# A change to a kernel

A Trainium2 kernel in raw Bass. Each change is traced through the code before it is run; then its result is given, and at the end why.

## The inputs

The reference program's inputs, by name, type and shape:

~~~text
x: float32 [32, 64, 512]
ctx_768: float32 [32, 512, 384]
mask_BxS2_bf1: bool [32, 512]
L0_xattn_Wq: float32 [512, 512]
L0_xattn_Wk: float32 [384, 512]
L0_xattn_Wv: float32 [384, 512]
L0_xattn_Wo: float32 [512, 512]
L0_attn_wq: float32 [512, 512]
L0_attn_wk: float32 [512, 512]
L0_attn_wv: float32 [512, 512]
L0_attn_wo: float32 [512, 512]
L0_ffn_w_router: float32 [512]
L0_ffn_W1: float32 [512, 2048]
L0_ffn_b1: float32 [2048]
L0_ffn_W2: float32 [2048, 512]
L0_ffn_b2: float32 [512]
~~~

## The kernel

This version passes the check below. Parts that the changes do not touch are left out, as marked.

~~~python
from contextlib import ExitStack
import numpy as np
import concourse.bass as bass
from concourse import mybir
F32 = mybir.dt.float32
F32R = mybir.dt.float32r
U8 = mybir.dt.uint8
ALU = mybir.AluOpType
ACT = mybir.ActivationFunctionType
AX_X = mybir.AxisListType.X
P = 128
HEADS = 16
BIG = 1.0e30
LN_EPS = 1e-5
class Map:
    def __init__(self, nc, start):
        self.nc, self.at = nc, (start + 63) // 64 * 64
    def __call__(self, name, shape, dt):
        size = 1 if dt == U8 else 4
        for n in shape[1:]:
            size *= n
        t = self.nc.alloc_sbuf_tensor_at(name, shape, dt, offset=self.at)
        self.at += (size + 63) // 64 * 64
        return t
def perceiver_layer(nc, x, ctxT, mask, wq, wk, wv, wo, aq, ak, av, ao, router, w1, b1, w2, b2,
                    cos_tab, sin_tab, causal, same_in, before_in, fold_in, slot_in, out):
    B, SQ, D = x.shape
    _, C, SK = ctxT.shape
    HD = D // HEADS
    DT, CT, KT = D // P, C // P, SK // P
    G = B * SQ // P
    BPG = P // SQ
    CH = 4
# ... lines 34 to 39 left out
    with stack:
        def sem(name):
            return stack.enter_context(nc.semaphore(name))
        s_stood = sem("stood")
        def settle(eng):
            eng.sem_inc(s_stood, 1)
        psum = stack.enter_context(nc.psum_tensor("psum", [P, 8, 512], F32))
        bank = [psum[:, i, :] for i in range(8)]
        def at_least(eng, sem, value):
            if not isinstance(value, int) or value > 0:
                eng.wait_ge(sem, value)
        always = Map(nc, nc.sbuf_base)
        tok = always("tok", [P, G, D], F32)
        ident = always("ident", [P, P], F32)
# ... lines 54 to 66 left out
        wo_at = m.at
# ... lines 68 to 100 left out
        PT_end = m.at
# ... lines 102 to 122 left out
        s_mx, s_ex, s_ri, s_pn = sem("p2_mx"), sem("p2_ex"), sem("p2_ri"), sem("p2_pn")
        s_Pt, s_KVe = sem("p2_Pt"), sem("p2_KVe")
# ... lines 125 to 127 left out
        PRODUCTS = 3
        HALVES = 2
        GPT = BPG * HALVES
        GROUPS = G * GPT
        SLOTS = 4 * GROUPS
        ITEMS = 4 * GROUPS
# ... lines 134 to 140 left out
        def pe_item(pe, g, q, m, parts=range(CT)):
# ... lines 142 to 174 left out
        def pe_values(pe, g, q, first, place=PV_bank):
# ... lines 176 to 190 left out
        def pe_turn(pe, g, q, r, first=False):
            i = GPT * g + q
            pe.wait_ge(s_pn, 4 * i + r + 1)
            if not (first and q == 0 and r == 0):
                pe.wait_ge(s_Pt, 4 * i + r)
            for kt in range(KT):
                ins = pe.transpose(T_bank[:, kt * P:(kt + 1) * P], prob[:, r, kt * P:(kt + 1) * P], ident[:])
            ins.then_inc(s_T, 1)
        def pe_outputs(pe, g, place=Wo_bank):
# ... lines 200 to 206 left out
        def pe_group(pe, g, q, first=False, fill=None, filled=None):
# ... lines 208 to 235 left out
        def act_turn(act, g, q, r, first=False):
# ... lines 237 to 240 left out
            act.activation(PT[:, r, :, :].rearrange("p k n -> p (k n)"), T_bank, ACT.Copy).then_inc(s_Pt, 1)
# ... lines 242 to 245 left out
        def act_outputs(act, g, q, first=False, place=PV_bank):
            i = GPT * g + q
            act.wait_ge(s_PV, i)
            if q == 1 and not first:
# ... lines 250 to 256 stand in the diff
                act_outputs(act, g, q, first)
            act_norm(act, g, q, 0)
            act_exp(act, g, q, 2)
            if fill:
                fill()
            act_norm(act, g, q, 1)
            if turn_sooner:
                act_turn(act, g, q, 0, first)
                act_exp(act, g, q, 3)
            else:
                act_exp(act, g, q, 3)
                act_turn(act, g, q, 0, first)
            act_norm(act, g, q, 2)
# ... lines 270 to 275 stand in the diff
            if r == 0:
                dve.wait_ge(s_S, i + 1)
                if q % HALVES == 0:
                    dve.wait_ge(s_mb, BPG * g + b + 1)
                settle(dve)
            dve.tensor_tensor_reduce(prob[:, r, :], S_bank[r], mbias[:, b, :], 1.0,
                                     3.0e38, ALU.add, ALU.min, nmx[:, r:r + 1]).then_inc(s_mx, 1)
        def dve_inverse(dve, g, q, r):
            dve.wait_ge(s_ex, 4 * (GPT * g + q) + r + 1)
            dve.reciprocal(rinv[:, r:r + 1], rsum[:, r:r + 1]).then_inc(s_ri, 1)
        def dve_outputs(dve, g, q, place=PV_bank):
            dve.wait_ge(s_Oh, GPT * g + q)
            dve.tensor_tensor(outputs_part(OT_l, q), place[:, 0:2 * SQ].rearrange("p (c n) -> p c n", c=2),
                              outputs_part(OT_h, q).bitcast(F32), ALU.subtract).then_inc(s_Ol, 1)
# ... lines 290 to 292 left out
        def dve_add(dve, g, place=Wo_bank):
# ... lines 294 to 297 left out
        def dve_group(dve, g, q, first=False, fill=None):
# ... lines 299 to 334 left out
        def layer_norm(act, t):
            act.wait_ge(s3_cu, 1 if isinstance(t, int) and t < G - 2 else 2)
            act.activation(xn3[:], tok[:, bass.ds(t, 1), :].rearrange("p a n -> p (a n)"), ACT.Identity,
                           bias=sh3[:, bass.ds(t, 1)], scale=rs3[:, bass.ds(t, 1)]).then_inc(s3_xn, 1)
        def dve_slot(dve, g, j, first=False, last=False, tail=False, fill=None):
# ... lines 340 to 433 left out
        def pool_tile(pool, g, first=False, last=False):
# ... lines 435 to 444 left out
        qw_h = m("aq_h", [P, DT, D], F32R)
        qw_r = Map(nc, m.at)("aq_r", [P, DT, D], F32)
        qw_l = m("aq_l", [P, DT, D], F32R)
# ... lines 448 to 460 stand in the diff
        s3_st, s3_ag, s3_mv = sem("p3_st"), sem("p3_ag"), sem("p3_mv")
# ... lines 462 to 602 left out
            def transpose(c, k):
                pe.wait_ge(s_xn, CH * (c + 1))
                if c >= 1:
                    pe.wait_ge(s_lo, DT * (c - 1) + k + 1)
                for t in range(CH):
                    ins = pe.transpose(bank[k][:, t * P:(t + 1) * P], xn[:, t, k * P:(k + 1) * P], ident[:])
                ins.then_inc(s_tr, 1)
# ... lines 610 to 659 left out
            pe.wait_ge(s_qe, DT * NCH)
# ... lines 661 to 670 stand in the diff
        def pool_cross(pool):
            tiles(pool, lambda g, first, last: pool_tile(pool, g, first, last))
            pool.wait_ge(s3_w[1], 16)
            pool_split(pool, kw_h, kw_l, kw_r)
            pool.wait_ge(s_KV, ITEMS - 8)
# ... lines 676 to 682 left out
        def pe_cross(pe):
            def first_tokens():
                pe.wait_ge(s_Pt, SLOTS - 8)
                pe_x(pe, 0, T_bank)
            def tile(g, first, last):
                for q in range(GPT - 1 if last else GPT):
                    if last and q == GPT - 2:
                        pe_group(pe, g, q, first, fill=first_tokens, filled=(s3_xl, 1))
                    else:
                        pe_group(pe, g, q, first)
            pe_item(pe, 0, -1, 2)
# ... lines 694 to 727 stand in the diff
                        act.activation(warm, epsb[:], ACT.Exp)
# ... lines 729 to 739 stand in the diff
                dve_x(dve, 0, 0, T_bank)
            def tile(g, first, last):
                for q in range(GPT - 1 if last else GPT):
                    fill = None
                    if last and q == 1:
                        fill = lambda: shifts(dve, slice(0, G - 2), 1)
                    if last and q == 2:
                        fill = first_tokens
                    dve_group(dve, g, q, first, fill)
            dve.sem_inc(s_x1, 1)
            for m in range(4):
# ... lines 751 to 774 stand in the diff
        KEEP = SQ // 2
# ... lines 776 to 781 left out
        same, before, fold = m("same", [P, P], F32), m("before", [P, SQ], F32), m("fold", [P, SQ], F32)
# ... lines 783 to 792 left out
        kw_l = m("ak_l", [P, DT, D], F32R)
        vw_h = m("av_h", [P, DT, D], F32R)
        vw_r = Map(nc, m.at)("av_r", [P, DT, D], F32)
# ... lines 796 to 820 stand in the diff
        s3_PV, s3_oa, s3_od, s3_Wo, s3_x = sem("p3_PV"), sem("p3_oa"), sem("p3_od"), sem("p3_Wo"), sem("p3_x")
        def has(t):
            return not isinstance(t, int) or 0 <= t < G
        def one_tile(t):
            return tok[:, bass.ds(t, 1), :].rearrange("p a n -> p (a n)")
        def project(pe, b, y_h, y_l, w_h, w_l, parts=range(DT)):
            for k in parts:
                for i, (y, w) in enumerate(((y_h, w_h), (y_h, w_l), (y_l, w_h))):
# ... lines 829 to 842 stand in the diff
                ins = pe.transpose(place[:, k * P:(k + 1) * P], xn3[:, k * P:(k + 1) * P], ident[:])
            ins.then_inc(s3_XT, 1)
        def output_projection(pe, buf, place=bank[2], parts=range(DT)):
            for n in parts:
                for i, (o, w) in enumerate(((o_h, ow_h), (o_h, ow_l), (o_l, ow_h))):
# ... lines 848 to 861 stand in the diff
                ins = pe.transpose(bank[h][:, r * P:(r + 1) * P],
                                   sm[:, buf, r, h, :, :].rearrange("p b k -> p (b k)"), ident[:])
            return ins
        def values(pe, buf, first_bank=0):
            for n in range(DT):
                for r in range(4):
                    for b in range(BPG):
                        rows, h = slice(b * SQ, (b + 1) * SQ), n * P + r * HD
                        ins = pe.matmul(bank[first_bank + b][head_rows(r), n * SQ:(n + 1) * SQ], v_s[rows, buf, h:h + HD],
# ... lines 871 to 949 stand in the diff
            src = psum[:, first_bank:first_bank + BPG, 0:DT * SQ].rearrange("p b (n q) -> p b n q", n=DT)
# ... lines 951 to 979 stand in the diff
                act.wait_ge(s3_w[3], 16)
                act.wait_ge(s_Wo, G)
                copy(ow_h[:], ow_r[:]).then_inc(s3_wa, 1)
# ... lines 983 to 985 left out
            if has(t - 1):
                at_least(act, s3_PV, t - 1)
                for h in range(2):
                    act.wait_ge(s3_PT, 2 * t - 1 + h)
                    copy(p_place(h), bank[h]).then_inc(s3_pa, 1)
# ... lines 991 to 993 left out
            if isinstance(t, int) and t == G - 2:
                act.wait_ge(s3_K, G)
                act_normalize(act, 1, (0, 1))
            if has(t - 1):
                at_least(act, s3_Wo, t - 2)
                act.wait_ge(s3_PV, t)
                src, high, _ = o_block(1 - par)
# ... lines 1001 to 1008 stand in the diff
                act.activation(s_, s_, ACT.Exp).then_inc(s3_ex, 1)
            if isinstance(t, int) and t == G - 4:
# ... lines 1011 to 1026 stand in the diff
            dve.bn_stats(st1[:], one_tile(t)).then_inc(s4_st, 1)
            dve.wait_ge(s4_st, t + 1)
            settle(dve)
# ... lines 1030 to 1032 left out
        def last_stats(dve, t):
            dve.wait_ge(s3_x, t + 1)
# ... lines 1035 to 1041 left out
        def dve_deviations(dve, tiles, done):
            dve.wait_ge(s4_sd, done + 1)
            dve.reciprocal(rs3[:, tiles], rs3[:, tiles]).then_inc(s4_rs, 1)
            dve.wait_ge(s4_rs, done + 1)
# ... lines 1046 to 1056 stand in the diff
                                            in1=cmask[:].rearrange("p (a u) k -> p a (u k)", a=1)
                                            .broadcast_to([P, 4, 4 * SQ]), op0=ALU.mult, op1=ALU.add)
        def dve_o(dve, tile, buf, first_bank=0):
# ... lines 1060 to 1071 stand in the diff
                dve.wait_ge(s3_wa, 1)
                dve.tensor_tensor(ow_l[:], ow_r[:], ow_h[:].bitcast(F32), ALU.subtract).then_inc(s3_wd, 1)
            if has(t + 1):
# ... lines 1075 to 1077 left out
                        dve_dot(dve, n)
                if isinstance(t, int) and t == G - 2:
# ... lines 1080 to 1089 stand in the diff
                dve_mask(dve, par).then_inc(s3_ms, 1)
                dve.wait_ge(s3_ms, t + 1)
                at_least(dve, s3_su, t)
                dve.tensor_reduce(mx3[:], sm[:, par].rearrange("p n l b k -> p (n l b) k"), AX_X,
                                  ALU.max).then_inc(s3_mx, 1)
            if has(t - 1):
                dve_o(dve, t - 1, 1 - par)
            if isinstance(t, int) and t == G - 4:
                dve_deviations(dve, FIRST, 0)
# ... lines 1099 to 1106 stand in the diff
            elif isinstance(t, int) and t == G - 2:
# ... lines 1108 to 1111 left out
            if has(t):
                dve.wait_ge(s3_ex, t + 1)
                dve.tensor_reduce(rc3[:, 0, :], sm[:, par].rearrange("p n l b k -> p (n l b) k"), AX_X,
                                  ALU.add).then_inc(s3_sm, 1)
# ... lines 1116 to 1134 stand in the diff
                settle(pool)
                pool.tensor_tensor(s_, s_, mx3[:].rearrange("p (u a) -> p u a", a=1).broadcast_to([P, HEADS, SQ]),
                                   ALU.subtract).then_inc(s3_su, 1)
                pool.wait_ge(s3_rc, t + 1)
                settle(pool)
                pool.tensor_tensor(s_, s_, rc3[:, 1, :].rearrange("p (u a) -> p u a", a=1)
# ... lines 1141 to 1152 stand in the diff
        m = Map(nc, wo_at)
# ... lines 1154 to 1161 left out
        y_h, y_l = Map(nc, slot_at(0))("y_h", [P, 4, D], F32R), Map(nc, slot_at(1))("y_l", [P, 4, D], F32R)
        xs_l = m("xs_l", [P, DT, ST * P], F32R)
        DEEP = 4
        w_h, w_l = m("w_h", [P, DEEP, 2, D], F32R), m("w_l", [P, DEEP, 2, D], F32R)
# ... lines 1166 to 1189 left out
        s4_oh, s4_G, s4_T = sem("p4_oh"), sem("p4_G"), sem("p4_T")
# ... lines 1191 to 1220 left out
        def split_low(pool, n, e):
            pool.wait_ge(s5_wh, n + 1)
            settle(pool)
            pool.tensor_tensor(w_l[:, e], w_r[e][:], w_h[:, e].bitcast(F32), ALU.subtract).then_inc(s5_wl, 1)
# ... lines 1225 to 1292 left out
        def pe_spread(pe, c):
            pe.wait_ge(s4_dg, c + 1)
            if c >= 2:
                pe.wait_ge(s4_oc, 2)
                pe.wait_ge(s4_gl, 2 * c)
            pe.matmul(bank4(c, 0)[:, 0:CH * SQ], same[:], dg[c % 2][:].rearrange("p a n -> p (a n)"),
                      start=True, stop=True).then_inc(s4_R, 1)
        def pe_gather(pe, c, h):
            pe.wait_ge(s4_oh, CH * c + 2 * h + 2)
            if c >= 2:
                pe.wait_ge(s4_gl, 2 * c)
                pe.wait_ge(s4_oc, c)
            for k in range(DT):
                for e in range(2):
                    mine = slice(e * BPG * KEEP, (e + 1) * BPG * KEEP)
                    for r in range(2):
                        ins = pe.matmul(bank4(c, 1 + h)[r * P // 2:(r + 1) * P // 2, k * P + mine.start:k * P + mine.stop],
                                        xn4[:, SLOT_OF[c], 2 * h + e, k * P + r * P // 2:k * P + (r + 1) * P // 2],
                                        oh[:, c % 2, 2 * h + e, mine], start=True, stop=True,
                                        tile_position=(0, r * P // 2))
            ins.then_inc(s4_G, 1)
        def pe_transpose(pe, c):
            pe.wait_ge(s4_oh, CH * c + CH)
            if c >= 2:
                pe.wait_ge(s4_gl, 2 * c + 1)
            for t in range(CH):
                ins = pe.transpose(bank4(c, 3)[:, t * P:(t + 1) * P], oh[:, c % 2, t, :], ident[:])
            ins.then_inc(s4_T, 1)
        LAST = G - 1
        PAR = LAST % 2
        first_hidden = bank[4]
        def hidden_part(pe, place, e, cols):
            there = slice(cols.start % (4 * P), cols.start % (4 * P) + cols.stop - cols.start)
            for k in range(DT):
                for i, (w, y) in enumerate(((w_h, xs_h), (w_l, xs_h), (w_h, xs_l))):
                    ins = pe.matmul(place[:, there], w[:, e, 0, k * P:(k + 1) * P], y[:, k, cols],
# ... lines 1329 to 1362 stand in the diff
            for h in range(2):
                probabilities(pe, PAR, h).then_inc(s3_PT, 1)
            pe.wait_ge(s3_x, LAST - 1)
# ... lines 1366 to 1370 left out
            values(pe, PAR).then_inc(s3_PV, 1)
# ... lines 1372 to 1374 left out
            pe.wait_ge(s3_x, LAST)
            pe.wait_ge(s3_od, G)
# ... lines 1377 to 1390 stand in the diff
            act.wait_ge(s3_su, G)
            last = sm[:, PAR].rearrange("p a b c d -> p (a b c d)")
            act.activation(last, last, ACT.Exp).then_inc(s3_ex, 1)
            act.wait_ge(s3_PV, LAST)
            src, high, _ = o_block(1 - PAR)
            copy(high, src).then_inc(s3_oa, 1)
# ... lines 1397 to 1450 left out
        with nc.Block() as block:
# ... lines 1452 to 1480 left out
            def _(pool):
# ... lines 1482 to 1488 stand in the diff
                    t = tok[:, bass.ds(n, 1), :].rearrange("p a n -> p (a n)")
                    pool.tensor_tensor(t, t, xn4_rows[:, bass.ds(row, 1), :].rearrange("p a n -> p (a n)"),
                                       ALU.add).then_inc(s4_tk, 1)
                def split(f, n, e, q):
                    if isinstance(n, int) and n == 0:
# ... lines 1494 to 1499 stand in the diff
                        pool.wait_ge(s4_xn, CH * (2 * q + 2))
                    split_low(pool, n, e)
# ... lines 1502 to 1505 left out
                def finish(q):
                    if q < SC - 1:
                        return
                    for t in range(TPC * q, TPC * (q + 1)):
                        if by_act(t):
                            pool.wait_ge(s5_u, updated(t))
                            pool.tensor_tensor(tok[:, t, :], tok[:, t, :], hid[:, t % 2, :], ALU.add).then_inc(s5_xp, 1)
# ... lines 1513 to 1679 left out
def constants(queries, hd, theta=10000.0):
    freq = np.float32(1.0) / np.float32(theta) ** (np.arange(0, hd, 2, dtype=np.float32) / np.float32(hd))
    ang = np.arange(queries, dtype=np.float32)[:, None] * freq[None, :]
    cos = np.repeat(np.cos(ang), 2, axis=1)
    sin = np.stack([-np.sin(ang), np.sin(ang)], axis=-1).reshape(queries, hd)
    seen = np.tril(np.ones((queries, queries), bool))
    token, batch = np.arange(P), np.arange(P) // queries
# ... lines 1687 to 1693 stand in the diff
            "fold": (np.arange(queries)[None, :] == token[:, None] % queries).astype(np.float32),
            "slot": np.stack([np.where(x, slot % keep, -1) for x in mine], axis=1).astype(np.float32)}
# ... lines 1696 to 1722 left out
~~~

## The check

Each version is built for the chip and then run in the instruction-level simulator with its race detector on. The run must end, and the outputs must be finite and agree with the reference within bounds. A version can fail by a data race, a semaphore race, a deadlock, NaN or inf, wrong values, a read of memory that it has not written, or a refusal by the build. The simulator fills memory that was never written with NaN and refuses most reads of bytes that still belong to an earlier tile.

## Change 1, to the kernel above

~~~diff
--- before.py
+++ after.py
@@ -250,7 +250,7 @@
                 act.wait_ge(s_Wo, g)
             act.activation(outputs_part(OT_h, q), place[:, 0:2 * SQ].rearrange("p (c n) -> p c n", c=2),
                            ACT.Copy).then_inc(s_Oh, 1)
-        def act_group(act, g, q, first=False, fill=None, turn_sooner=False):
+        def act_group(act, g, q, first=False, fill=None, turn_sooner=False, between_turns=None):
             act_exp(act, g, q, 0)
             act_exp(act, g, q, 1)
             if not (first and q == 0):
@@ -270,6 +270,8 @@
             act_turn(act, g, q, 1)
             act_norm(act, g, q, 3)
             act_turn(act, g, q, 2)
+            if between_turns:
+                between_turns()
             act_turn(act, g, q, 3)
         def dve_max(dve, g, q, r):
             i, b = GPT * g + q, q // HALVES
@@ -448,13 +450,13 @@
         kw_h_at = m.at
         kw_h = m("ak_h", [P, DT, D], F32R)
         kw_r = Map(nc, ctx_end)("ak_r", [P, DT, D], F32)
-        rope = m("rope", [P, 2, HD], F32)
+        rope = m("rope", [P, 2, SQ], F32)
         cmask = m("cmask", [P, 4, SQ], F32)
         masks_end = m.at
         xn3 = m("xn3", [P, D], F32)
         assert m.at <= ctx_end
         m = Map(nc, ctx_end)
-        x3_h, x3_l = m("x3_h", [P, 2, DT, P], F32R), m("x3_l", [P, 2, DT, P], F32R)
+        x3a_h, x3a_l = m("x3a_h", [P, 2, DT, P], F32R), m("x3a_l", [P, 2, DT, P], F32R)
         s3_w = [sem(f"p3_w{i}") for i in range(4)]
         s3_c = sem("p3_const")
         s3_wp, s3_wa, s3_wd = sem("p3_wp"), sem("p3_wa"), sem("p3_wd")
@@ -661,10 +663,10 @@
         def sp_cross(sp):
             tiles(sp, lambda g, first, last: sp_tile(sp, g, first, last))
             sp.wait_ge(s_cx, 2 * B)
+            sp.dma_start(rope[:, 0, :], cos_tab).then_inc(s3_c, 16)
+            sp.dma_start(rope[:, 1, :], sin_tab).then_inc(s3_c, 16)
             for i in range(BPG):
                 rows = slice(i * SQ, (i + 1) * SQ)
-                sp.dma_start(rope[rows, 0, :], cos_tab).then_inc(s3_c, 16)
-                sp.dma_start(rope[rows, 1, :], sin_tab).then_inc(s3_c, 16)
                 sp.dma_start(cmask[rows, :, :], causal.rearrange("q (a k) -> q a k", a=1).broadcast_to([SQ, 4, SQ])).then_inc(s3_c, 16)
             sp.wait_ge(s_S, GROUPS)
             sp.dma_start(ow_r[:], ao.rearrange("(t p) n -> p t n", p=P)).then_inc(s3_w[3], 16)
@@ -694,34 +696,47 @@
             pe_item(pe, 0, -1, 3)
             tiles(pe, tile)
             END = G - 1, GPT - 1
+            pe.wait_ge(s_KVe, ITEMS - 1)
+            pe_x(pe, 1, bank[2])
             pe_scores(pe, *END, False)
             pe_values(pe, *END, False)
             pe.wait_ge(s3_wp, 4 * DT)
+            pe.wait_ge(s3_xl, 2)
+            project_pair(pe, bank[2], 0, qw_h, qw_l, (0, 1)).then_inc(s3_Q, 1)
+            pe_turn(pe, *END, 0)
             pe.wait_ge(s_KVe, ITEMS)
-            project(pe, bank[2], x3_h[:, 0], x3_l[:, 0], qw_h, qw_l).then_inc(s3_Q, 1)
-            pe_turn(pe, *END, 0)
-            project(pe, bank[3], x3_h[:, 0], x3_l[:, 0], kw_h, kw_l, (0, 1))
+            project_pair(pe, bank[3], 0, qw_h, qw_l, (2, 3)).then_inc(s3_K, 1)
             pe_turn(pe, *END, 1)
-            project(pe, bank[3], x3_h[:, 0], x3_l[:, 0], kw_h, kw_l, (2, 3)).then_inc(s3_K, 1)
+            pe.wait_ge(s3_rq, 2)
+            project_pair(pe, bank[2], 0, kw_h, kw_l, (0, 1)).then_inc(s3_Q, 1)
             pe_turn(pe, *END, 2)
+            pe.wait_ge(s_mx, SLOTS)
+            pe_x(pe, 2, bank[5])
+            pe.wait_ge(s3_rk, 2)
+            project_pair(pe, bank[3], 0, kw_h, kw_l, (2,))
+            pe_turn(pe, *END, 3)
+            project_pair(pe, bank[3], 0, kw_h, kw_l, (3,)).then_inc(s3_K, 1)
+            pe_x(pe, 3, bank[7])
             pe.wait_ge(s3_wp, 6 * DT)
             pe.wait_ge(s_Ol, GROUPS - 1)
-            project(pe, bank[1], x3_h[:, 0], x3_l[:, 0], vw_h, vw_l, (0, 1))
-            pe_turn(pe, *END, 3)
-            project(pe, bank[1], x3_h[:, 0], x3_l[:, 0], vw_h, vw_l, (2,))
-            pe.wait_ge(s_mx, SLOTS)
-            pe_x(pe, 1, bank[5])
+            project_values(pe, bank[1], 0).then_inc(s3_V, 1)
             pe_values(pe, G, 0, False, bank[4])
-            project(pe, bank[1], x3_h[:, 0], x3_l[:, 0], vw_h, vw_l, (3,)).then_inc(s3_V, 1)
             pe_outputs(pe, G, bank[6])
         def act_cross(act):
             def first_tokens():
                 act.wait_ge(s3_wp, 2 * DT)
                 act_x(act, 0, 0, T_bank)
+            def second_tokens():
+                act.wait_ge(s3_XT, 1)
+                layer_norm(act, 1)
+            def third_tokens():
+                act_x(act, 2, 2, bank[5])
+                layer_norm(act, 3)
             def tile(g, first, last):
                 for q in range(GPT - 1 if last else GPT):
                     act_group(act, g, q, first, fill=first_tokens if last and q == GPT - 2 else None,
-                              turn_sooner=last and q == 1)
+                              turn_sooner=last and q == 1,
+                              between_turns=second_tokens if last and q == GPT - 2 else None)
                     if last and q == 0:
                         act.wait_ge(s3_mv, G - 2)
                         act.activation(rs3[:, 0:G - 2], mv3[:, 0:G - 2, 1], ACT.Sqrt, bias=epsb[:]).then_inc(s3_sd, 1)
@@ -729,11 +744,11 @@
                     if last and q == 1:
                         act.wait_ge(s_cx, 2 * B)
                         layer_norm(act, 0)
-                    if last and q == 2:
-                        layer_norm(act, 1)
             tiles(act, tile)
-            act_group(act, G - 1, GPT - 1, turn_sooner=True)
-            act_x(act, 1, 1, bank[5])
+            act_x(act, 1, 1, bank[2])
+            layer_norm(act, 2)
+            act_group(act, G - 1, GPT - 1, turn_sooner=True, between_turns=third_tokens)
+            act_x(act, 3, 3, bank[7])
             act_outputs(act, G, 0, place=bank[4])
         def dve_cross(dve):
             def first_tokens():
@@ -751,24 +766,22 @@
                 dve_item(dve, 0, -1, m)
             tiles(dve, tile)
             END = G - 1, GPT - 1
+            dve_x(dve, 1, 1, bank[2])
             for r in range(3):
                 dve_max(dve, *END, r)
             dve_inverse(dve, *END, 0)
             dve_max(dve, *END, 3)
             dve_inverse(dve, *END, 1)
             dve_outputs(dve, *END)
-            dve.wait_ge(s3_c, 16 * 3 * BPG)
-            dve.wait_ge(s3_Q, 1)
-            rotate_cos(dve, bank[2], s3_ak, 0).then_inc(s3_rq, 1)
             dve_inverse(dve, *END, 2)
-            rotate_sin(dve, bank[2], 0)
-            rotate_sin(dve, bank[2], 1).then_inc(s3_rq, 1)
             dve_inverse(dve, *END, 3)
-            dve.wait_ge(s3_K, 1)
-            rotate_cos(dve, bank[3], s3_aq, 1).then_inc(s3_rk, 1)
-            rotate_sin(dve, bank[3], 0)
-            rotate_sin(dve, bank[3], 1).then_inc(s3_rk, 1)
-            dve_x(dve, 1, 1, bank[5])
+            dve.wait_ge(s3_c, 16 * (2 + BPG))
+            rotate_low(dve, -2)
+            rotate_high(dve, -2)
+            rotate_low(dve, -1)
+            dve_x(dve, 2, 2, bank[5])
+            rotate_high(dve, -1)
+            dve_x(dve, 3, 3, bank[7])
             dve_outputs(dve, G, 0, bank[4])
             dve_add(dve, G, bank[6])
             dve_stats(dve, G)
@@ -796,25 +809,30 @@
         vw_l = m("av_l", [P, DT, D], F32R)
         ow_r = m("ao_r", [P, DT, D], F32)
         assert m.at <= PT_end, (m.at, PT_end)
-        k_T = Map(nc, m.at + 2 * 1024)("k_T", [P, DT, P], F32)
+        other = Map(nc, m.at + 4 * 1024)
+        qT1, kT1 = other("qT1", [P, DT, 2, P], F32), other("kT1", [P, DT, 2, P], F32)
+        assert other.at <= PT_end - 16 * 1024
         sm = Map(nc, PT_end - 16 * 1024)("sm", [P, 2, DT, 2, BPG, SQ], F32)
         v_s = Map(nc, PT_end - 8 * 1024)("v", [P, 2, D], F32)
         m = Map(nc, PT_end)
         r_cos = m("r_cos", [P, D], F32)
-        q_r, k_r = m("q_r", [P, D], F32), m("k_r", [P, D], F32)
+        m = Map(nc, m.at + 4 * 1024)
         mx3, rc3 = m("mx3", [P, HEADS], F32), m("rc3", [P, 2, HEADS], F32)
         o_h, o_l = m("o_h", [P, 2, DT, BPG, SQ], F32R), m("o_l", [P, 2, DT, BPG, SQ], F32R)
         assert m.at <= ctx_at, (m.at, ctx_at)
         m = Map(nc, base)
         r_sin = m("r_sin", [P, D], F32)
-        q_T = m("q_T", [P, DT, P], F32)
         pT = m("pT", [P, 2, 4, 2, SQ], F32)
+        m = Map(nc, wo_at - 16 * 1024)
+        qT0, kT0 = m("qT0", [P, DT, 2, P], F32), m("kT0", [P, DT, 2, P], F32)
+        x3b_h, x3b_l = m("x3b_h", [P, 2, DT, P], F32R), m("x3b_l", [P, 2, DT, P], F32R)
         assert m.at <= wo_at
+        q_T, k_T = (qT0, qT1), (kT0, kT1)
+        x3_h, x3_l = (x3a_h, x3b_h), (x3a_l, x3b_l)
         s3_XT, s3_xh, s3_xl = sem("p3_XT"), sem("p3_xh"), sem("p3_xl")
-        s3_Q, s3_K, s3_V, s3_Tq, s3_Tk = sem("p3_Q"), sem("p3_K"), sem("p3_V"), sem("p3_Tq"), sem("p3_Tk")
+        s3_Q, s3_K, s3_V = sem("p3_Q"), sem("p3_K"), sem("p3_V")
         s3_rq, s3_rk, s3_aq, s3_ak = sem("p3_rq"), sem("p3_rk"), sem("p3_aq"), sem("p3_ak")
-        s3_v = sem("p3_v")
-        s3_qa, s3_kT = sem("p3_qa"), sem("p3_kT")
+        s3_v, s3_am = sem("p3_v"), sem("p3_am")
         s3_S, s3_ms, s3_mx, s3_su, s3_ex = sem("p3_S"), sem("p3_ms"), sem("p3_mx"), sem("p3_su"), sem("p3_ex")
         s3_sm, s3_rc, s3_pn = sem("p3_sum"), sem("p3_rc"), sem("p3_pn")
         s3_PT, s3_pa = sem("p3_PT"), sem("p3_pa")
@@ -829,14 +847,18 @@
                     ins = pe.matmul(b, y[:, k, :], w[:, k, :], start=(k == 0 and i == 0),
                                     stop=(k == DT - 1 and i == PRODUCTS - 1))
             return ins
-        def project_low_last(pe, b, y_h, y_l, w_h, w_l, low):
-            for k in range(DT):
-                pe.matmul(b, y_h[:, k, :], w_h[:, k, :], start=(k == 0), stop=False)
-                pe.matmul(b, y_h[:, k, :], w_l[:, k, :], start=False, stop=False)
-            pe.wait_ge(s3_xl, low)
-            for k in range(DT):
-                ins = pe.matmul(b, y_l[:, k, :], w_h[:, k, :], start=False, stop=(k == DT - 1))
+        def project_pair(pe, b, pair, w_h, w_l, blocks):
+            y_h, y_l = x3_h[pair], x3_l[pair]
+            for j in blocks:
+                out = b[:, j % 2 * 2 * P:(j % 2 + 1) * 2 * P].rearrange("p (t n) -> p t n", t=2)
+                for k in range(DT):
+                    for i, (w, y) in enumerate(((w_h, y_h), (w_l, y_h), (w_h, y_l))):
+                        ins = pe.matmul(out, w[:, k, j * P:(j + 1) * P], y[:, :, k, :], start=(k == 0 and i == 0),
+                                        stop=(k == DT - 1 and i == PRODUCTS - 1))
             return ins
+        def project_values(pe, b, ph):
+            pair, e = ph // 2 % 2, ph % 2
+            return project(pe, b, x3_h[pair][:, e], x3_l[pair][:, e], vw_h, vw_l)
         def pe_x(pe, t, place):
             pe.wait_ge(s3_xn, t + 1)
             for k in range(DT):
@@ -848,14 +870,15 @@
                     ins = pe.matmul(place, o[:, buf, n, :, :].rearrange("p b q -> p (b q)"), w[:, n, :],
                                     start=(n == 0 and i == 0), stop=(n == DT - 1 and i == PRODUCTS - 1))
             return ins
-        def scores(pe):
+        def scores(pe, ph):
+            pair, e = ph // 2 % 2, ph % 2
             for n in range(DT):
                 for b in range(BPG):
                     q, c = slice(b * SQ, (b + 1) * SQ), (n // 2 * BPG + b) * SQ
                     for r in range(4):
                         ins = pe.matmul(bank[4 + r][n % 2 * SQ:(n % 2 + 1) * SQ, c:c + SQ],
-                                        q_T[head_rows(r), n, q], k_T[head_rows(r), n, q], start=True, stop=True,
-                                        tile_position=(r * HD, n % 2 * SQ))
+                                        q_T[pair][head_rows(r), n, e, q], k_T[pair][head_rows(r), n, e, q],
+                                        start=True, stop=True, tile_position=(r * HD, n % 2 * SQ))
             return ins
         def probabilities(pe, buf, h):
             for r in range(4):
@@ -871,79 +894,57 @@
                                         pT[rows, n // 2, r, n % 2, :], start=True, stop=True,
                                         tile_position=(b * SQ, r * HD))
             return ins
-        def x_bank(t):
-            if isinstance(t, int) and t == 2:
-                return bank[0]
-            return bank[2] if isinstance(t, int) and t < 4 else bank[3]
-        def v_bank(t):
-            return bank[3] if isinstance(t, int) and t == 2 else bank[1]
-        def pe3(pe, t, par):
-            nxt = 1 - par
-            first_keys = range(DT) if isinstance(t, int) and t == 1 else (0, 1)
-            if isinstance(t, int) and t == 1:
-                pe.wait_ge(s3_xh, t + 2)
-                project_low_last(pe, bank[2], x3_h[:, nxt, :, :], x3_l[:, nxt, :, :], qw_h, qw_l,
-                                 t + 2).then_inc(s3_Q, 1)
-            elif has(t + 1):
-                pe.wait_ge(s3_xl, t + 2)
-                project(pe, bank[2], x3_h[:, nxt, :, :], x3_l[:, nxt, :, :], qw_h, qw_l).then_inc(s3_Q, 1)
+        def units(t):
+            return has(t + 2)
+        def pe3(pe, t, ph):
+            par, nxt, pair = ph % 2, 1 - ph % 2, 1 - ph // 2
+            w_h, w_l = (kw_h, kw_l) if par else (qw_h, qw_l)
+            if units(t):
+                pe.wait_ge(s3_xl, min(t + 4, G) if isinstance(t, int) else t + 4)
+                pe.wait_ge(s3_rq, 2 * t + 4)
+                at_least(pe, s3_x, t - 2)
+                project_pair(pe, bank[2], pair, w_h, w_l, (0, 1)).then_inc(s3_Q, 1)
+                pe.wait_ge(s3_rk, 2 * t + 4)
+                project_pair(pe, bank[3], pair, w_h, w_l, (2,))
             if isinstance(t, int) and t == G - 2:
+                pe.wait_ge(s3_rk, 2 * G)
+                project_values(pe, bank[3], ph + 1).then_inc(s3_V, 1)
                 pe.wait_ge(s3_ms, G - 2)
                 pe_spread(pe, 0)
-            if has(t):
-                pe.wait_ge(s3_aq, t + 1)
-                at_least(pe, s3_od, t - 1)
-                for n in range(DT):
-                    ins = pe.transpose(bank[0][:, n * P:(n + 1) * P], q_r[:, n * P:(n + 1) * P], ident[:])
-                ins.then_inc(s3_Tq, 1)
-                pe.wait_ge(s3_ak, t + 1)
-                pe.wait_ge(s3_v, t + 1)
-                for n in range(DT):
-                    ins = pe.transpose(bank[1][:, n * P:(n + 1) * P], k_r[:, n * P:(n + 1) * P], ident[:])
-                ins.then_inc(s3_Tk, 1)
-            if has(t + 1):
-                ins = project(pe, bank[3], x3_h[:, nxt, :, :], x3_l[:, nxt, :, :], kw_h, kw_l, first_keys)
-                if len(first_keys) == DT:
-                    ins.then_inc(s3_K, 1)
             if has(t - 1):
                 pe.wait_ge(s3_pn, t)
-                pe.wait_ge(s3_qa, t + 1)
-                pe.wait_ge(s3_kT, t + 1)
+                at_least(pe, s3_od, t - 1)
+                pe.wait_ge(s3_v, t + 1)
                 for h in range(2):
                     probabilities(pe, nxt, h).then_inc(s3_PT, 1)
-            if has(t + 1) and len(first_keys) < DT:
-                project(pe, bank[3], x3_h[:, nxt, :, :], x3_l[:, nxt, :, :], kw_h, kw_l, (2, 3)).then_inc(s3_K, 1)
+            if units(t):
+                project_pair(pe, bank[3], pair, w_h, w_l, (3,)).then_inc(s3_K, 1)
             if has(t):
-                pe.wait_ge(s3_kT, t + 1)
-                pe.wait_ge(s3_qa, t + 1)
+                pe.wait_ge(s3_aq, t + 2)
+                pe.wait_ge(s3_ak, t + 2)
                 at_least(pe, s3_ms, t)
                 if isinstance(t, int) and t == 0:
                     pe.wait_ge(s_x1, G + 1)
                 if isinstance(t, int) and t == G - 2:
                     pe.wait_ge(s4_eq, 2 * CH)
-                scores(pe).then_inc(s3_S, 1)
+                scores(pe, ph).then_inc(s3_S, 1)
             if has(t - 1):
                 pe.wait_ge(s3_pa, 2 * t)
                 settle(pe)
                 values(pe, nxt).then_inc(s3_PV, 1)
             if has(t - 2):
-                pe.wait_ge(s3_rq, 2 * t + 4)
+                pe.wait_ge(s3_rq, min(2 * t + 6, 2 * G) if isinstance(t, int) else 2 * t + 6)
                 if isinstance(t, int) and t == 2:
                     pe.wait_ge(s3_wd, 1)
                 pe.wait_ge(s3_od, t - 1)
                 output_projection(pe, par).then_inc(s3_Wo, 1)
-            if has(t + 2):
-                if isinstance(t, int) and t < 2:
-                    pe.wait_ge(s3_rq, 2 * t + 4)
-                else:
-                    pe.wait_ge(s3_rk, 2 * t + 4)
-                pe_x(pe, t + 2, x_bank(t + 2))
+            if has(t + 4):
+                pe.wait_ge(s3_rk, 2 * t + 6)
+                pe_x(pe, t + 4, bank[3])
             if has(t + 1) and not (isinstance(t, int) and t == G - 2):
-                if v_bank(t + 1) is bank[1]:
-                    at_least(pe, s3_od, t)
-                else:
-                    pe.wait_ge(s3_rk, 2 * t + 4)
-                project(pe, v_bank(t + 1), x3_h[:, nxt, :, :], x3_l[:, nxt, :, :], vw_h, vw_l).then_inc(s3_V, 1)
+                at_least(pe, s3_od, t)
+                pe.wait_ge(s3_v, t + 1)
+                project_values(pe, bank[1], ph + 1).then_inc(s3_V, 1)
         def head_rows(r):
             return slice(r * HD, (r + 1) * HD)
         def o_block(buf, first_bank=0):
@@ -951,29 +952,26 @@
             return src, o_h[:, buf].rearrange("p n b q -> p b n q"), o_l[:, buf].rearrange("p n b q -> p b n q")
         def p_place(h):
             return pT[:, h].rearrange("p r c q -> p (r c q)")
-        def act_x(act, t, par, place):
+        def x_part(x, ph):
+            return x[ph // 2 % 2][:, ph % 2].rearrange("p n c -> p (n c)")
+        def act_x(act, t, ph, place):
             act.wait_ge(s3_XT, t + 1)
-            at_least(act, s3_V, t - 1)
-            act.activation(x3_h[:, par].rearrange("p n c -> p (n c)"), place, ACT.Copy).then_inc(s3_xh, 1)
-        def act3(act, t, par):
+            at_least(act, s3_V, t - 3)
+            act.activation(x_part(x3_h, ph), place, ACT.Copy).then_inc(s3_xh, 1)
+        def act3(act, t, ph):
+            par = ph % 2
             copy = lambda o, i: act.activation(o, i, ACT.Copy)
             if has(t):
                 act.wait_ge(s3_V, t + 1)
                 at_least(act, s3_PV, t - 1)
-                copy(v_s[:, par, :], v_bank(t)).then_inc(s3_v, 1)
+                copy(v_s[:, par, :], bank[1]).then_inc(s3_v, 1)
             if isinstance(t, int) and t == G - 2:
                 split_high(act, 0, 0)
-            if has(t + 2):
-                act.wait_ge(s3_XT, t + 2)
-                layer_norm(act, t + 2)
+            if has(t + 4):
+                act.wait_ge(s3_XT, t + 4)
+                layer_norm(act, t + 4)
             if isinstance(t, int) and t == G - 3:
                 act_normalize(act, 0, (1, 2))
-            if has(t):
-                act.wait_ge(s3_Tq, t + 1)
-                at_least(act, s3_S, t)
-                copy(q_T[:].rearrange("p n c -> p (n c)"), bank[0]).then_inc(s3_qa, 1)
-                act.wait_ge(s3_Tk, t + 1)
-                copy(k_T[:].rearrange("p n c -> p (n c)"), bank[1]).then_inc(s3_kT, 1)
             if isinstance(t, int) and t == G - 3:
                 act_normalize(act, 0, (3,))
             if isinstance(t, int) and t == 0:
@@ -1001,8 +999,8 @@
                 copy(high, src).then_inc(s3_oa, 1)
             if isinstance(t, int) and t == G - 2:
                 act_normalize(act, 1, (2, 3))
-            if has(t + 2):
-                act_x(act, t + 2, par, x_bank(t + 2))
+            if has(t + 4):
+                act_x(act, t + 4, ph, bank[3])
             if has(t):
                 act.wait_ge(s3_su, t + 1)
                 s_ = sm[:, par].rearrange("p a b c d -> p (a b c d)")
@@ -1011,16 +1009,32 @@
                 act.wait_ge(s3_wd, 1)
                 act.wait_ge(s4_nm, 1)
                 act_normalize(act, 0, (0,))
-        def rotate_cos(dve, psum_bank, pool_sem, pool_count):
-            at_least(dve, pool_sem, pool_count)
-            p4 = psum_bank.rearrange("p (h i) -> p h i", h=HEADS)
-            return dve.tensor_tensor(r_cos[:].rearrange("p (h i) -> p h i", h=HEADS), p4,
-                                     rope[:, 0:1, :].broadcast_to([P, HEADS, HD]), ALU.mult)
-        def rotate_sin(dve, psum_bank, e):
-            swapped = psum_bank.rearrange("p (h i e) -> p h i e", h=HEADS, e=2)[:, :, :, 1 - e]
-            o = r_sin[:].rearrange("p (h i e) -> p h i e", h=HEADS, e=2)[:, :, :, e]
-            w = rope[:, 1:2, e::2].broadcast_to([P, HEADS, HD // 2])
-            return dve.tensor_tensor(o, swapped, w, ALU.mult)
+        SWAP = [i ^ 1 for i in range(32)]
+        by_position = lambda x: x.rearrange("p (u q) -> p u q", q=SQ)
+        UNIT = 2 * 2 * BPG
+        def rotate(dve, place, rotated):
+            dve.tensor_tensor(by_position(r_cos[:]), by_position(place),
+                              rope[:, 0:1, :].broadcast_to([P, UNIT, SQ]), ALU.mult).then_inc(rotated, 1)
+            dve.stream_shuffle(r_sin[:], place, SWAP).then_inc(rotated, 1)
+        def rotate_low(dve, t):
+            dve.wait_ge(s3_Q, t + 3)
+            at_least(dve, s3_ak, t + 2)
+            rotate(dve, bank[2], s3_rq)
+        def rotate_high(dve, t):
+            dve.wait_ge(s3_K, t + 3)
+            dve.wait_ge(s3_aq, t + 3)
+            rotate(dve, bank[3], s3_rk)
+        def pool_rotate(pool, t, ph, h, rotated, done):
+            x = (k_T if ph % 2 else q_T)[1 - ph // 2]
+            pool.wait_ge(rotated, 2 * t + 6)
+            settle(pool)
+            pool.tensor_tensor(by_position(r_sin[:]), by_position(r_sin[:]),
+                               rope[:, 1:2, :].broadcast_to([P, UNIT, SQ]), ALU.mult).then_inc(s3_am, 1)
+            pool.wait_ge(s3_am, 2 * t + 5 + h)
+            at_least(pool, s3_S, t)
+            settle(pool)
+            pool.tensor_tensor(x[:, 2 * h:2 * h + 2].rearrange("p m t n -> p (m t n)"), r_cos[:], r_sin[:],
+                               ALU.add).then_inc(done, 1)
         def next_stats(dve, t):
             dve.wait_ge(s3_x, t + 1)
             settle(dve)
@@ -1046,11 +1060,9 @@
             dve.scalar_tensor_tensor(out=nmr[:, tiles], in0=mv3[:, tiles, 0], scalar=-1.0, in1=rs3[:, tiles],
                                      op0=ALU.mult, op1=ALU.mult).then_inc(s4_nm, 1)
         FIRST, MIDDLE, REST = slice(0, 2 * CH), slice(2 * CH, 3 * CH), slice(3 * CH, G)
-        def dve_x(dve, t, par, place):
+        def dve_x(dve, t, ph, place):
             dve.wait_ge(s3_xh, t + 1)
-            dve.tensor_tensor(x3_l[:, par].rearrange("p n c -> p (n c)"), place,
-                              x3_h[:, par].rearrange("p n c -> p (n c)").bitcast(F32),
-                              ALU.subtract).then_inc(s3_xl, 1)
+            dve.tensor_tensor(x_part(x3_l, ph), place, x_part(x3_h, ph).bitcast(F32), ALU.subtract).then_inc(s3_xl, 1)
         def dve_mask(dve, par):
             return dve.scalar_tensor_tensor(out=sm[:, par].rearrange("p r l b k -> p r (l b k)"),
                                             in0=psum[:, 4:8, 0:4 * SQ], scalar=SCALE,
@@ -1060,12 +1072,10 @@
             src, high, low = o_block(buf, first_bank)
             dve.wait_ge(s3_oa, tile + 1)
             dve.tensor_tensor(low, src, high.bitcast(F32), ALU.subtract).then_inc(s3_od, 1)
-        def dve3(dve, t, par):
-            if has(t + 1):
-                dve.wait_ge(s3_Q, t + 2)
-                rotate_cos(dve, bank[2], s3_ak, t + 1).then_inc(s3_rq, 1)
-                rotate_sin(dve, bank[2], 0)
-                rotate_sin(dve, bank[2], 1).then_inc(s3_rq, 1)
+        def dve3(dve, t, ph):
+            par = ph % 2
+            if units(t):
+                rotate_low(dve, t)
             if isinstance(t, int) and t == 1:
                 shifts(dve, slice(G - 2, G), 2)
             if isinstance(t, int) and t == 2:
@@ -1080,10 +1090,8 @@
                     dve.wait_ge(s4_on, 1)
                     dve_compare(dve, 0, range(CH))
                     dve_one_hot(dve, 0, range(CH))
-                dve.wait_ge(s3_K, t + 2)
-                rotate_cos(dve, bank[3], s3_aq, t + 2).then_inc(s3_rk, 1)
-                rotate_sin(dve, bank[3], 0)
-                rotate_sin(dve, bank[3], 1).then_inc(s3_rk, 1)
+            if units(t):
+                rotate_high(dve, t)
             if has(t):
                 dve.wait_ge(s3_S, t + 1)
                 at_least(dve, s3_PT, 2 * t - 2)
@@ -1099,8 +1107,8 @@
             if has(t - 2):
                 dve.wait_ge(s3_Wo, t - 1)
                 dve.tensor_tensor(one_tile(t - 2), bank[2], one_tile(t - 2), ALU.add).then_inc(s3_x, 1)
-            if has(t + 2):
-                dve_x(dve, t + 2, par, x_bank(t + 2))
+            if has(t + 4):
+                dve_x(dve, t + 4, ph, bank[3])
             if isinstance(t, int) and t == G - 3:
                 dve_dot(dve, CH - 1)
                 dve_diagonal(dve, 0)
@@ -1116,19 +1124,15 @@
                 dve.wait_ge(s3_sm, t + 1)
                 at_least(dve, s3_pn, t)
                 dve.reciprocal(rc3[:, 1, :], rc3[:, 0, :]).then_inc(s3_rc, 1)
-        def pool3(pool, t, par):
-            if has(t + 1):
-                pool.wait_ge(s3_rq, 2 * t + 4)
-                at_least(pool, s3_Tq, t + 1)
-                settle(pool)
-                pool.tensor_tensor(q_r[:], r_cos[:], r_sin[:], ALU.add).then_inc(s3_aq, 1)
-                if isinstance(t, int) and t == G - 2:
-                    pool.wait_ge(s4_oh, CH)
-                    split_low(pool, 0, 0)
-                pool.wait_ge(s3_rk, 2 * t + 4)
-                at_least(pool, s3_Tk, t + 1)
-                settle(pool)
-                pool.tensor_tensor(k_r[:], r_cos[:], r_sin[:], ALU.add).then_inc(s3_ak, 1)
+        def pool3(pool, t, ph):
+            par = ph % 2
+            if units(t):
+                pool_rotate(pool, t, ph, 0, s3_rq, s3_aq)
+            if isinstance(t, int) and t == G - 2:
+                pool.wait_ge(s4_oh, CH)
+                split_low(pool, 0, 0)
+            if units(t):
+                pool_rotate(pool, t, ph, 1, s3_rk, s3_ak)
             if has(t):
                 s_ = sm[:, par].rearrange("p n l b k -> p (n l b) k")
                 pool.wait_ge(s3_mx, t + 1)
@@ -1141,12 +1145,12 @@
                                    .broadcast_to([P, HEADS, SQ]), ALU.mult).then_inc(s3_pn, 1)
         def steps(eng, step, end):
             for t in range(4):
-                step(eng, t, t % 2)
-            with eng.Fori(2, G // 2 - 2) as h:
-                for i in range(2):
-                    step(eng, 2 * h + i, i)
+                step(eng, t, t)
+            with eng.Fori(1, G // 4 - 1) as h:
+                for i in range(4):
+                    step(eng, 4 * h + i, i)
             for t in range(G - 4, end):
-                step(eng, t, t % 2)
+                step(eng, t, t % 4)
         KB = 1024
         SLOT_OF = (3, 0, 1, 2)
         XN = len(SLOT_OF)
@@ -1329,34 +1333,22 @@
                                     start=(k == 0 and i == 0), stop=(k == DT - 1 and i == PRODUCTS - 1))
             return ins
         def pe_end(pe):
-            pe.wait_ge(s3_aq, G)
+            pe.wait_ge(s3_ms, LAST)
+            scores(pe, LAST % 4).then_inc(s3_S, 1)
+            pe.wait_ge(s3_x, LAST - 2)
             pe.wait_ge(s3_od, LAST - 1)
-            for n in range(DT):
-                ins = pe.transpose(bank[0][:, n * P:(n + 1) * P], q_r[:, n * P:(n + 1) * P], ident[:])
-            ins.then_inc(s3_Tq, 1)
-            pe.wait_ge(s3_ak, G)
-            for n in range(DT):
-                ins = pe.transpose(bank[3][:, n * P:(n + 1) * P], k_r[:, n * P:(n + 1) * P], ident[:])
-            ins.then_inc(s3_Tk, 1)
-            project(pe, bank[1], x3_h[:, PAR, :, :], x3_l[:, PAR, :, :], vw_h, vw_l).then_inc(s3_V, 1)
-            pe.wait_ge(s3_qa, G)
-            pe.wait_ge(s3_kT, G)
-            pe.wait_ge(s3_ms, LAST)
-            scores(pe).then_inc(s3_S, 1)
-            pe.wait_ge(s3_x, LAST - 2)
-            output_projection(pe, PAR, parts=(0, 1))
+            output_projection(pe, PAR).then_inc(s3_Wo, 1)
+            pe.wait_ge(s3_v, G)
+            pe_gather(pe, 0, 0)
+            pe.wait_ge(s3_ms, G)
+            pe_gather(pe, 0, 1)
             pe.wait_ge(s3_pn, LAST)
-            pe.wait_ge(s3_v, G)
             for h in range(2):
                 probabilities(pe, 1 - PAR, h).then_inc(s3_PT, 1)
-            pe_gather(pe, 0, 0)
-            output_projection(pe, PAR, parts=(2, 3)).then_inc(s3_Wo, 1)
+            pe_spread(pe, 1)
+            pe_transpose(pe, 0)
             pe.wait_ge(s3_pa, 2 * LAST)
             values(pe, 1 - PAR).then_inc(s3_PV, 1)
-            pe.wait_ge(s3_ms, G)
-            pe_gather(pe, 0, 1)
-            pe_spread(pe, 1)
-            pe_transpose(pe, 0)
             pe.wait_ge(s3_od, LAST)
             output_projection(pe, 1 - PAR, bank[6]).then_inc(s3_Wo, 1)
             pe.wait_ge(s3_pn, G)
@@ -1377,14 +1369,9 @@
             output_projection(pe, PAR, bank[6]).then_inc(s3_Wo, 1)
         def act_end(act):
             copy = lambda o, i: act.activation(o, i, ACT.Copy)
-            act.wait_ge(s3_Tq, G)
-            act.wait_ge(s3_S, LAST)
-            copy(q_T[:].rearrange("p n c -> p (n c)"), bank[0]).then_inc(s3_qa, 1)
-            act.wait_ge(s3_Tk, G)
-            copy(k_T[:].rearrange("p n c -> p (n c)"), bank[3]).then_inc(s3_kT, 1)
             act.wait_ge(s3_V, G)
             act.wait_ge(s3_PV, LAST - 1)
-            copy(v_s[:, PAR, :], bank[1]).then_inc(s3_v, 1)
+            copy(v_s[:, PAR, :], bank[3]).then_inc(s3_v, 1)
             for h in range(2):
                 act.wait_ge(s3_PT, 2 * LAST - 1 + h)
                 copy(p_place(h), bank[h]).then_inc(s3_pa, 1)
@@ -1482,7 +1469,9 @@
                 pool_start(pool)
                 pool_cross(pool)
                 pool.memset(ones[:], 1.0).then_inc(s4_on, 1)
-                pool3(pool, -1, 1)
+                for t in (-2, -1):
+                    pool_rotate(pool, t, t % 4, 0, s3_rq, s3_aq)
+                    pool_rotate(pool, t, t % 4, 1, s3_rk, s3_ak)
                 steps(pool, pool3, G)
                 def add(n, row):
                     settle(pool)
@@ -1494,6 +1483,7 @@
                         return
                     if isinstance(n, int) and n == 1:
                         pool.wait_ge(s4_oh, 2 * CH)
+                        pool.wait_ge(s3_pn, G)
                     if isinstance(n, int) and n == 2:
                         pool.wait_ge(s3_PV, G)
                     if isinstance(f, int) and f == DEEP - 1:
@@ -1687,7 +1677,8 @@
     same = batch[:, None] == batch[None, :]
     keep, slot = queries // 2, np.arange(P)
     mine = [(slot // keep)[None, :] == (2 * e + batch)[:, None] for e in (0, 1)]
-    return {"cos": cos.astype(np.float32), "sin": sin.astype(np.float32),
+    by_feature = lambda x: np.tile(x.T, (P // hd, 1)).astype(np.float32)
+    return {"cos": by_feature(cos), "sin": by_feature(sin),
             "causal": np.where(seen, 0.0, -BIG).astype(np.float32),
             "same": same.astype(np.float32),
             "before": (np.arange(queries)[None, :] < token[:, None] % queries).astype(np.float32),
~~~

### Trace

1. Hunks in order.
 - `act_group` gains `between_turns`, called between turns 2 and 3.
 - `rope` becomes [P,2,SQ]. `x3_h/x3_l` become `x3a_*`.
 - `sp_cross` loads cos and sin once each.
 - `pe_cross`, `act_cross` and `dve_cross` prepare tiles 1, 2 and 3 in banks 2, 5 and 7 and use `project_pair`, `rotate_low` and `rotate_high`.
 - Memory map: `qT0/kT0/x3b` lie below `wo_at`, `qT1/kT1` at `m.at + 4*1024`. `q_r`, `k_r` and `s3_Tq/Tk/qa/kT` go, `s3_am` arrives.
 - `scores`, `pe3`, `act3`, `dve3` and `pool3` take `ph`. `steps` runs four per trip.
 - `pe_end` loses the transposes of `q_r` and `k_r` and the last value projection, `act_end` the copies into `q_T` and `k_T`. Pool waits on `s3_pn` at n == 1. `constants` emits tables by feature.

2. Shapes. The printed slices fit D = 512, HD = 32, SQ = 64, BPG = 2, DT = 4; the slices FIRST, MIDDLE, REST and the four-entry `SLOT_OF` suggest G = 16. `project_pair` puts `w[:, k, j*P:(j+1)*P]` stationary and [P,2,128] moving, so block j fills 256 columns with features on partitions. Two blocks fill one 2 KiB bank. Does the second block's `start` harm the first? The Trainium skill's PSUM page says `first_mm` clears bits over the bank, not data; block 0 is complete by then, so its sums stay.

3. Rotation arithmetic. `UNIT` = 8 and 8*64 = 512, matching `r_cos`. `SWAP` exchanges i and i^1 within 32 partitions, and one head is 32 partitions. `np.tile(x.T, (4,1))` gives [128,64]; even rows hold -sin. The result is x·cos + swapped·sin, the same rotation. `stream_shuffle` reads PSUM on the Vector engine; the skill's VectorE tier table gives that op a PSUM rate. The pool operands are all SBUF.

4. Table DMA count: two plus BPG masks, 16*(2+2) = 64, and the wait is `16 * (2 + BPG)`. It agrees.

5. `r_cos/r_sin` handover. t = -2: `rotate_low` needs Q 1, makes rq 2; pool waits 2*(-2)+6 = 2, multiplies, `s3_am` 1 against 2t+5+0 = 1, adds, aq 1. `rotate_high` waits aq t+3 = 1, makes rk 2; pool am 2, ak 1. t = -1: low waits ak 1, Q 2. Middle t = 6: low waits ak 8, the high half of t = 5. Last t = 13: aq and ak reach 16. Each reuse is guarded.

6. Pairs. Pool writes pair `1 - ph // 2`: t = -2 has ph 2, so qT0; t = -1 kT0; t = 0 qT1; t = 1 kT1; t = 2 qT0 again after `s3_S` 2, when tiles 0 and 1 are scored. Scores of tile 2 wait aq 4 and ak 4, which t = 1 supplies. Tile 15 is scored in `pe_end` from pair 1, filled at t = 12 and 13; tile 14 already waited for aq and ak 16.

7. `x3` reuse. `act_x(4)` overwrites x3a half 0 after V 1; the tile-0 value projection follows the pair's q and k projections in PE order. At t = 2, `act_x(6)` writes x3b half 0 after V 3, and `pe3(1)` did the pair's k first. `pe3(2)` needs xl 6, from `dve_x(5)` in `dve3(1)`. At t = 13, `min(17,16)` asks 16, which is reached.

8. Banks 2 and 3. `pe3(t)` enters bank 2 after rq 2t+4 and x t-2, bank 3 after rk 2t+4 with xl t+4 covering the transposed tile there. Question: at t = 14 `units` is false, so the x wait is missing before `output_projection` overwrites bank 2. PE first waits `s3_pn` 14; that follows `s3_rc` 14, which the Vector engine issues in `dve3(13)` after the add reading bank 2. The `s4_eq` wait adds a Vector operation of `dve3(14)`. Its queue is strict FIFO by the skill's TensorE page, and its VectorE page says the next op starts after the pipe drains unless not held; the s3_rc instruction comes after the add in that queue, so its increment comes only once the add is done. Closed.

9. Banks 0 and 1. `probabilities` waits v t+1 and od t-1; `project_values` waits od t. Tile 15's values go to bank 3 after rk 32, and `act_end` copies bank 3 after V 16. `pe_gather(0,0)` comes after v 16.

10. Cross ending, hunt for a cycle.
 - PE: x(1), scores, values, Q1, turn 0, K1, turn 1, wait rq 2, Q2, turn 2, x(2), wait rk 2, block 2, turn 3.
 - ACT: `act_x(1)` and `layer_norm(2)` precede the group; `exp 3` follows turn 0; `third_tokens` needs XT 3, which PE gives after turn 2.
 - Vector: `dve_x(1)`, maxima, inverses, then rotations. Inverse 3 needs exp 3, needing turn 0 only.
 - rk 2 needs aq 1, hence pool past `pool_cross`. The removed code had PE wait `s3_wp` 6*DT before turn 3, so the splits do not depend on turn 3.
 - Low(-1) needs Q2 and ak 1; `dve_x(2)` follows `act_x(2)`; high(-1) needs K2 after turn 3. `dve_x(3)` needs XT 4. No cycle.

11. Early `xn3` writes. `layer_norm(1)` waits XT 1, (2) XT 2, (3) XT 3, (t+4) XT t+4; every overwrite follows the previous transposes. Symbolic tiles wait `s3_cu` 2, raised in `dve3(1)`.

12. `pe_x(1, bank[2])` waits only `s_KVe` ITEMS-1. The last item, odd index, would be in bank 3 if items alternate; the item bank lines are left out. Bank 3 still waits for ITEMS.

13. Memory. Four 4 KiB buffers fill exactly the 16 KiB below `wo_at`, the old K/V region by its place; `act_x(2)` and the first pool rotation both follow PE work after the last item. `qT1/kT1` are bounded by an assert and first written after Q 3, past the cross values. `rope` adds 256 bytes before `assert m.at <= ctx_end`; the total cannot be formed. Phase 4 slots against `qT1/kT1` are left out; the new `pool.wait_ge(s3_pn, G)` follows the last scores.

14. `pe_end`: `pe_spread(1)` and `pe_transpose(0)` move ahead of `values(1 - PAR)`. They need dg 2 and oh 4. oh 4 comes in `dve3(14)`; where dg 2 is made is left out, so a wait of that diagonal on PV 15 cannot be excluded. After ms 16 the score banks are free.

15. Weighing: all printed counters balance on first, middle and last trips. The riskiest new access is the rewriting of `r_cos/r_sin` between Vector and pool, closed by `at_least(dve, s3_ak, t + 2)` and `dve.wait_ge(s3_aq, t + 3)`. Residual risk lies in hidden phase 4 placement and the diagonal's order. The forecast is a pass.

Verdict before the run: it passes the check (chance of passing: 69 in 100).

### Result

The version passed the check. It also gave the right result on a Trainium2 chip.

## Why change 1 passed

A near version failed with a data race:

~~~text
RaceCondition: Single-core race (core 0)
WRITE(w_l_142) without proper synchronization with prior op READ(o_h_126) which is PE instruction #8680, but this WRITE is only synchronized with PE instructions through #8678.
Prior Instruction I-7561 :  PE Matmult out=[dt.float32@psum_set+3072:[[4096, 128], [1, 512]]] in=[dt.float32r@ao_l_113_set:[[2048, 128], [1, 512]], dt.float32r@o_h_126_set:[[1024, 128], [1, 128]]] start_tensor_calc=False stop_tensor_calc=False tile_size=(128, 128) tile_position=(0, 0) 
[cut]
~~~

From that version to this one:

~~~diff
--- before.py
+++ after.py
@@ -817,4 +817,5 @@
         m = Map(nc, PT_end)
         r_cos = m("r_cos", [P, D], F32)
+        m = Map(nc, m.at + 4 * 1024)
         mx3, rc3 = m("mx3", [P, HEADS], F32), m("rc3", [P, 2, HEADS], F32)
         o_h, o_l = m("o_h", [P, 2, DT, BPG, SQ], F32R), m("o_l", [P, 2, DT, BPG, SQ], F32R)
~~~

The near version shows one place where the change could break: the address of `o_h`. The change deletes `q_r, k_r = m("q_r", [P, D], F32), m("k_r", [P, D], F32)`, two 2 KiB buffers at D = 512. Without a replacement, `mx3`, `rc3`, `o_h` and `o_l` slide down 4 KiB.

`m = Map(nc, m.at + 4 * 1024)` after `r_cos` keeps them in place: `mx3` starts at `PT_end` plus 2 + 4 = 6 KiB, as before with 2 + 2 + 2.

The near version lacks exactly that line. Its message has a write of `w_l_142` over bytes that PE #8680 still reads as `o_h_126`, ordered with PE only through #8678. The output offset 3072 is 6 * 512, bank 6, so the reader is likely one of the `output_projection(..., bank[6])` calls in `pe_end`; the writer is likely `split_low`, the printed code that writes `w_l`. The message names neither line, and the offset of `w_l` is left out.

The rule, from the message: a write must be ordered after every earlier read of the same bytes. The gap adds no wait; it separates the addresses of this write and this read.

The trace in hindsight. The forecast was right, but the deciding line was missed: step 1 gives `m.at + 4*1024` only for `qT1/kT1`, and no step tests the second gap, after `r_cos`. The counters of steps 4 to 7 recount correctly (64; aq and ak 16 at t = 13; pair 1 for tile 15).

Step 12 is false in "waits only `s_KVe` ITEMS-1": `pe_x` also does `pe.wait_ge(s3_xn, t + 1)`, here 2.

Left-out lines carried step 12 (item banks), step 13 (phase 4 slots, the 16 KiB region, the total for the `ctx_end` assert) and step 14 (the diagonal). The pass settles these doubts for the simulator: the build's asserts hold, and no cycle or reported race follows. Step 15 pointed at hidden phase 4 placement, the right area, without the line that guards it.

To carry over. When a change deletes buffers from a sequential address map, recompute the start of every buffer after them and check it against later-phase buffers that reuse those bytes, because existing waits may cover only the old overlap.
